# A change to a kernel

A Trainium2 kernel in Tile. Each change is traced through the code before it is run; then its result is given, and at the end why.

## The reference

~~~python
import numpy as np
import jax
import jax.numpy as jnp
def _softmax(x, axis=-1):
    return jax.nn.softmax(x, axis=axis)
def _gelu(x):
    return jax.nn.gelu(x, approximate=True)
def _silu(x):
    return jax.nn.silu(x)
def _sigmoid(x):
    return jax.nn.sigmoid(x)
def _layernorm(x, axis=-1, eps=1e-5):
    m = jnp.mean(x, axis=axis, keepdims=True)
    v = jnp.var(x, axis=axis, keepdims=True)
    return (x - m) / jnp.sqrt(v + eps)
def _scatter_add(tgt, idx, src, axis=0):
    return tgt.at[idx].add(src)
def _segment_sum(src, seg, n):
    return jax.ops.segment_sum(src, seg, n)
kernel_name = 'mk_adj_ffn_d1_adj_256_a23c91'
def setup_inputs(seed: int = 0):
    np.random.seed(seed)
    _w = jnp.asarray
    def _rec_inputs():
        import jax
        import jax.numpy as jnp
        _gk = jax.random.key(seed)
        x = -0.000929 + 1 * jax.random.normal(jax.random.fold_in(_gk, 1), (4096, 256), jnp.float32)
        _w = (1.0 + jnp.arange(4096, dtype=jnp.float32)) ** -0.5
        _w = _w / _w.mean()
        _pij = jnp.clip(0.0078125 * _w[:, None] * _w[None, :], 0.0, 1.0)
        _a = jax.random.uniform(jax.random.fold_in(_gk, 2), (4096, 4096)) < _pij
        adj = _a.astype(jnp.int32)
        return x, adj
    x, adj = _rec_inputs()
    def _L0_gnn_setup():
        import jax, jax.numpy as jnp
        import numpy as np
        N, IN_DIM, OUT_DIM, HEADS = (4096, 256, 256, 4)
        HEAD_DIM = OUT_DIM // HEADS
        NEG_INF = -9000000000000000.0
        LN_EPS = 1e-05
        key = jax.random.key(seed)
        ks = jax.random.split(key, 8)
        x = jax.random.normal(ks[0], (N, IN_DIM), dtype=jnp.float32)
        adj = jax.random.randint(ks[1], (N, N), 0, 2, dtype=jnp.int32)
        W = jax.random.normal(ks[2], (HEADS, IN_DIM, HEAD_DIM), dtype=jnp.float32) * (1.0 / np.sqrt(IN_DIM))
        a1 = jax.random.normal(ks[3], (HEADS, HEAD_DIM), dtype=jnp.float32) * (1.0 / np.sqrt(2 * HEAD_DIM))
        a2 = jax.random.normal(ks[4], (HEADS, HEAD_DIM), dtype=jnp.float32) * (1.0 / np.sqrt(2 * HEAD_DIM))
        Wr = jax.random.normal(ks[5], (IN_DIM, OUT_DIM), dtype=jnp.float32) * (1.0 / np.sqrt(IN_DIM))
        br = jax.random.normal(ks[6], (OUT_DIM,), dtype=jnp.float32) * 0.01
        gamma = jnp.ones((OUT_DIM,), dtype=jnp.float32)
        beta = jnp.zeros((OUT_DIM,), dtype=jnp.float32)
        return {'x': x, 'adj': adj, 'W': W, 'a1': a1, 'a2': a2, 'Wr': Wr, 'br': br, 'gamma': gamma, 'beta': beta}
    _L0_gnn_all = _L0_gnn_setup()
    _L0_gnn_in = {k: v for k, v in _L0_gnn_all.items() if k in ('W', 'a1', 'a2', 'Wr', 'br', 'gamma', 'beta', )}
    del _L0_gnn_all
    def _L0_ffn_setup():
        import jax, jax.numpy as jnp
        import numpy as np
        TOP_K = 2
        key = jax.random.key(seed)
        ks = jax.random.split(key, 4)
        B, L, D, H, E = (8, 4096, 256, 1024, 8)
        s = 0.02
        return {'x': jax.random.normal(ks[0], (B, L, D), jnp.float32), 'Wg': jax.random.normal(ks[1], (D, E), jnp.float32) * s, 'bg': jnp.zeros((E,), jnp.float32), 'W1': jax.random.normal(ks[2], (E, D, H), jnp.float32) * s, 'b1': jnp.zeros((E, H), jnp.float32), 'W2': jax.random.normal(ks[3], (E, H, D), jnp.float32) * s, 'b2': jnp.zeros((E, D), jnp.float32)}
    _L0_ffn_all = _L0_ffn_setup()
    _L0_ffn_in = {k: v for k, v in _L0_ffn_all.items() if k in ('Wg', 'bg', 'W1', 'b1', 'W2', 'b2', )}
    del _L0_ffn_all
    return {
        "x": x,
        "adj": adj,
        "L0_gnn_W": _L0_gnn_in["W"],
        "L0_gnn_a1": _L0_gnn_in["a1"],
        "L0_gnn_a2": _L0_gnn_in["a2"],
        "L0_gnn_Wr": _L0_gnn_in["Wr"],
        "L0_gnn_br": _L0_gnn_in["br"],
        "L0_gnn_gamma": _L0_gnn_in["gamma"],
        "L0_gnn_beta": _L0_gnn_in["beta"],
        "L0_ffn_Wg": _L0_ffn_in["Wg"],
        "L0_ffn_bg": _L0_ffn_in["bg"],
        "L0_ffn_W1": _L0_ffn_in["W1"],
        "L0_ffn_b1": _L0_ffn_in["b1"],
        "L0_ffn_W2": _L0_ffn_in["W2"],
        "L0_ffn_b2": _L0_ffn_in["b2"],
    }
def reference(x, adj, L0_gnn_W, L0_gnn_a1, L0_gnn_a2, L0_gnn_Wr, L0_gnn_br, L0_gnn_gamma, L0_gnn_beta, L0_ffn_Wg, L0_ffn_bg, L0_ffn_W1, L0_ffn_b1, L0_ffn_W2, L0_ffn_b2):
    import jax
    import jax.numpy as jnp
    def _L0_gnn_ref(x, adj, W, a1, a2, Wr, br, gamma, beta):
        import jax, jax.numpy as jnp
        import numpy as np
        N, IN_DIM, OUT_DIM, HEADS = (4096, 256, 256, 4)
        HEAD_DIM = OUT_DIM // HEADS
        NEG_INF = -9000000000000000.0
        LN_EPS = 1e-05
        h = jnp.einsum('nd,hdk->hnk', x, W)
        s_col = jnp.einsum('hnk,hk->hn', h, a1)
        s_row = jnp.einsum('hnk,hk->hn', h, a2)
        e = jax.nn.leaky_relu(s_row[:, :, None] + s_col[:, None, :], negative_slope=0.2)
        e = jnp.where(adj[None, :, :] > 0, e, NEG_INF)
        att = jax.nn.softmax(e, axis=-1)
        h_prime = jnp.einsum('hij,hjk->hik', att, h)
        out = jnp.transpose(h_prime, (1, 0, 2)).reshape(N, OUT_DIM)
        residual = x @ Wr + br
        y = jax.nn.elu(out) + residual
        mu = jnp.mean(y, axis=-1, keepdims=True)
        var = jnp.var(y, axis=-1, keepdims=True)
        return gamma * (y - mu) / jnp.sqrt(var + LN_EPS) + beta
    def _L0_ffn_ref(x, Wg, bg, W1, b1, W2, b2):
        import jax, jax.numpy as jnp
        import numpy as np
        TOP_K = 2
        B, L, D = x.shape
        E = W1.shape[0]
        xf = x.reshape(-1, D)
        gate_logits = xf @ Wg + bg
        top_w, top_i = jax.lax.top_k(gate_logits, TOP_K)
        top_w = jax.nn.softmax(top_w, axis=-1)
        w_dense = jnp.sum(jax.nn.one_hot(top_i, E, dtype=xf.dtype) * top_w[..., None], axis=1)
        out = jnp.zeros_like(xf)
        for e in range(E):
            h = jax.nn.gelu(xf @ W1[e] + b1[e], approximate=False)
            out = out + w_dense[:, e:e + 1] * (h @ W2[e] + b2[e])
        return out.reshape(B, L, D)
    x = x + _L0_gnn_ref(_layernorm(x, axis=-1), adj, L0_gnn_W, L0_gnn_a1, L0_gnn_a2, L0_gnn_Wr, L0_gnn_br, L0_gnn_gamma, L0_gnn_beta)
    x = x + _L0_ffn_ref((_layernorm(x, axis=-1))[None], L0_ffn_Wg, L0_ffn_bg, L0_ffn_W1, L0_ffn_b1, L0_ffn_W2, L0_ffn_b2)[0]
    return x
~~~

## The kernel

This version passes the check below. Lines that stand in the diff are not repeated here, as marked.

~~~python
from contextlib import ExitStack
import concourse.bass as bass
import concourse.tile as tile
from concourse import bass_isa, mybir
from concourse._compat import with_exitstack
from concourse.bass import ts
from concourse.masks import make_identity
F32 = mybir.dt.float32
I32 = mybir.dt.int32
BF16 = mybir.dt.bfloat16
AF = mybir.ActivationFunctionType
OP = mybir.AluOpType
AX = mybir.AxisListType
PSUM = bass.MemoryType.PSUM
P = 128
EPS = 1e-5
# ... lines 17 to 22 stand in the diff
def gat_then_moe(
    ctx: ExitStack,
    tc: tile.TileContext,
    x: bass.AP,
    adjT: bass.AP,
    W: bass.AP,
    a1: bass.AP,
    a2: bass.AP,
    Wr: bass.AP,
    br: bass.AP,
    gamma: bass.AP,
    beta: bass.AP,
    Wg: bass.AP,
    bg: bass.AP,
    W1: bass.AP,
    b1: bass.AP,
    W2: bass.AP,
    b2: bass.AP,
    out: bass.AP,
):
    nc = tc.nc
    N, D = x.shape
    H, _, K = W.shape
    E, _, F = W1.shape
    NT = N // P
    DC = D // P
# ... lines 49 to 54 stand in the diff
    const = ctx.enter_context(tc.tile_pool(name="const", bufs=1))
    small = ctx.enter_context(tc.tile_pool(name="small", bufs=3))
    ident = const.tile([P, P], F32)
# ... lines 58 to 68 stand in the diff
        s = small.tile([P, n], F32, tag="s", name="s")
        nc.scalar.activation(s, v, AF.Sqrt)
        r = small.tile([P, n], F32, tag="r", name="r")
        nc.vector.reciprocal(r, s)
        q = small.tile([P, n], F32, tag="q", name="q")
        nc.vector.tensor_tensor(q, r, r, OP.mult)
        nc.vector.tensor_tensor(q, q, v, OP.mult)
        nc.vector.tensor_scalar(q, q, -0.5, 1.5, op0=OP.mult, op1=OP.add)
        nc.vector.tensor_tensor(r, r, q, OP.mult)
        return r
    def mean_rstd(src):
        mv = small.tile([P, TB, 2], F32, tag="mv", name="mv")
        for t in range(TB):
            st = small.tile([P, 6], F32, tag="st", name="st")
            nc.vector.bn_stats(st, src[:, t, :])
# ... lines 84 to 95 stand in the diff
                nc.tensor.transpose(pt[c][:, ts(t, P)], xn[:, ts(c, P)], ident)
        for c in range(DC):
            if c % 2 == 0:
                nc.scalar.copy(dst[:, c, ts(b, B)], pt[c])
            else:
                nc.vector.tensor_copy(dst[:, c, ts(b, B)], pt[c])
    with tc.tile_pool(name="gat", bufs=1) as gat:
        wall = gat.tile([P, DC, HK + H], F32)
        wr = gat.tile([P, DC, D], F32)
        a1b = gat.tile([P, HK], F32)
        a2b = gat.tile([P, HK], F32)
        gam = gat.tile([P, D], F32)
        bet = gat.tile([P, D], F32)
        brm = gat.tile([1, D], F32)
        for c in range(DC):
            nc.scalar.dma_start(
                wall[:, c, :HK].rearrange("p (h k) -> p h k", h=H),
                W[:, ts(c, P), :].rearrange("h p k -> p h k"),
            )
        nc.scalar.dma_start(a1b, over_partitions(a1, HK))
        nc.scalar.dma_start(a2b, over_partitions(a2, HK))
        nc.scalar.dma_start(wr, Wr.rearrange("(c p) d -> p c d", p=P))
        nc.scalar.dma_start(gam, over_partitions(gamma, D))
        nc.scalar.dma_start(bet, over_partitions(beta, D))
        nc.scalar.dma_start(brm, br.rearrange("(o d) -> o d", o=1))
        nc.vector.tensor_scalar(brm, brm, -1.0, None, op0=OP.add)
        wa2 = gat.tile([P, DC, H, P], F32)
        for c in range(DC):
            for ab, is_col in ((a1b, True), (a2b, False)):
                pr = small.tile([P, HK], F32, tag="pr", name="pr")
                nc.vector.tensor_tensor(pr, wall[:, c, :HK], ab, OP.mult)
                wa = small.tile([P, H], F32, tag="wa", name="wa")
                nc.vector.tensor_reduce(
                    wa, pr.rearrange("p (h k) -> p h k", h=H), AX.X, OP.add
                )
                if is_col:
                    nc.vector.tensor_copy(wall[:, c, HK:], wa)
                else:
                    nc.vector.tensor_copy(
                        wa2[:, c], wa.unsqueeze(2).to_broadcast([P, H, P])
                    )
        xnT = gat.tile([P, DC, N], F32)
        ha = gat.tile([P, NT, H, K1], F32)
        nc.gpsimd.memset(ha[:, :, :, K : K + 1], 1.0)
        sc = gat.tile([P, NT, H], F32)
        hbar = gat.tile([P, H, K], F32)
        flag = gat.tile([P, 1], I32)
        cmx = gat.tile([P, 2 * H], F32)
        eb = gat.tile([P, NT, H], F32)
        ed = gat.tile([P, NT, H], F32)
        with tc.tile_pool(name="prep", bufs=3) as prep, tc.tile_pool(
            name="prep_ps", bufs=2, space=PSUM
        ) as pps:
            mean_w = prep.tile([P, P], F32, bufs=1)
            nc.vector.memset(mean_w, 1.0 / N)
            pm = pps.tile([P, H, K], F32, bufs=1)
            for b in range(NB):
                norm_transposed(b, xnT, prep, pps)
                for t in range(b * TB, (b + 1) * TB):
                    ph = pps.tile([P, HK + H], F32)
                    for c in range(DC):
                        nc.tensor.matmul(
                            ph, xnT[:, c, ts(t, P)], wall[:, c, :],
                            start=(c == 0), stop=(c == DC - 1),
                        )
                    nc.scalar.copy(
                        ha[:, t, :, :K], ph[:, :HK].rearrange("p (h k) -> p h k", h=H)
                    )
                    nc.vector.tensor_copy(sc[:, t, :], ph[:, HK:])
                    nc.tensor.matmul(
                        pm, mean_w, ha[:, t, :, :K], start=(t == 0), stop=(t == NT - 1)
                    )
            nc.vector.tensor_copy(hbar, pm)
            ext = prep.tile([P, 2 * H], F32)
            nc.vector.tensor_reduce(
                ext[:, :H], sc.rearrange("p t h -> p h t"), AX.X, OP.max
            )
            nc.vector.tensor_reduce(
                ext[:, H:], sc.rearrange("p t h -> p h t"), AX.X, OP.min, negate=True
            )
            nc.gpsimd.partition_all_reduce(cmx, ext, P, bass_isa.ReduceOp.max)
            wide = prep.tile([P, H], F32)
            nc.vector.tensor_tensor(wide, cmx[:, :H], cmx[:, H:], OP.add)
            widest = prep.tile([P, 1], F32)
            nc.vector.tensor_reduce(widest, wide, AX.X, OP.max)
            nc.vector.tensor_scalar(flag, widest, SPREAD, None, op0=OP.is_gt)
            low = prep.tile([P, NT, H], F32)
            nc.vector.tensor_tensor(
                low, sc, cmx[:, :H].unsqueeze(1).to_broadcast([P, NT, H]), OP.subtract
            )
            nc.scalar.activation(eb, low, AF.Exp, scale=1.0 - SLOPE)
            nc.scalar.activation(ed, low, AF.Exp, scale=SLOPE)
        def load_adj(pool, b, g, bufs):
            at = pool.tile([P, TB, B], I32, tag="adj", name="adj", bufs=bufs)
            nc.sync.dma_start(
                at, adjT[ts(g, B), ts(b, B)].rearrange("(t p) i -> p t i", p=P)
            )
            return at
        def row_scores(b, psum, put):
            for h in range(H):
                pr = psum.tile([P, B], F32, tag="prow", name="prow", bufs=1)
                for c in range(DC):
                    nc.tensor.matmul(
                        pr, wa2[:, c, h, :], xnT[:, c, ts(b, B)],
                        start=(c == 0), stop=(c == DC - 1),
                    )
                put(h, pr)
        def attend(acc, w, j):
            for h in range(H):
                nc.tensor.matmul(
# ... lines 206 to 212 stand in the diff
                    nc.scalar.copy(u[:, h, :], acc[h])
                else:
                    nc.vector.tensor_copy(u[:, h, :], acc[h])
            yield
            raw = work.tile([P, TB, H, K1], F32, tag="raw", name="raw", bufs=1)
            for t in range(TB):
                pt = psum.tile([P, H, K1], F32, tag="ptr", name="ptr", bufs=2)
                for h in range(H):
                    nc.tensor.transpose(
                        pt[:, h, :], u[:, h, ts(t, P)], ident[:K1, :K1]
                    )
                nc.scalar.copy(raw[:, t], pt)
                if t % 2:
                    yield
            shape = [P, TB, H, K]
            none = small.tile([P, TB, H], F32, tag="none", name="none")
            nc.vector.tensor_scalar(none, raw[:, :, :, K], 0.0, None, op0=OP.is_equal)
            z = small.tile([P, TB, H], F32, tag="z", name="z")
            nc.vector.tensor_tensor(z, raw[:, :, :, K], none, OP.add)
            nc.vector.reciprocal(z, z)
            y = work.tile([P, TB, D], F32, tag="y", name="y")
            y4 = y.rearrange("p t (h k) -> p t h k", h=H)
            m = work.tile([P, TB, D], F32, tag="m", name="m", bufs=1)
            m4 = m.rearrange("p t (h k) -> p t h k", h=H)
            nc.vector.tensor_tensor(
                y4, raw[:, :, :, :K], z.unsqueeze(3).to_broadcast(shape), OP.mult
            )
            nc.gpsimd.tensor_tensor(
                m4,
                hbar.unsqueeze(1).to_broadcast(shape),
                none.unsqueeze(3).to_broadcast(shape),
                OP.mult,
            )
            nc.gpsimd.tensor_tensor(y, y, m, OP.add)
            nc.vector.tensor_scalar(m, y, 0.0, None, op0=OP.min)
            nc.scalar.activation(m, m, AF.Exp)
            nc.vector.scalar_tensor_tensor(y, y, 0.0, m, op0=OP.max, op1=OP.add)
            yield
            for t in range(0, TB, 2):
                pr = psum.tile([P, 2, D], F32, tag="pres", name="pres", bufs=1)
                for i in range(2):
                    for c in range(DC):
                        nc.tensor.matmul(
                            pr[:, i, :], xnT[:, c, ts(b * TB + t + i, P)], wr[:, c, :],
                            start=(c == 0), stop=False,
                        )
                    nc.tensor.matmul(pr[:, i, :], ones, brm, start=False, stop=True)
                nc.vector.tensor_tensor(y[:, t : t + 2, :], y[:, t : t + 2, :], pr, OP.add)
            yield
            mv, r = mean_rstd(y)
            for t in range(TB):
                nc.vector.tensor_scalar(
                    y[:, t, :], y[:, t, :], mv[:, t, 0:1], r[:, t : t + 1],
                    op0=OP.subtract, op1=OP.mult,
                )
# ... lines 268 to 275 stand in the diff
        )
        with tc.If(general > 0) as chosen:
            with tc.tile_pool(name="gen", bufs=2) as work, tc.tile_pool(
                name="gen_ps", bufs=1, space=PSUM
            ) as psum:
                full = [P, H, B]
                for b in range(NB):
                    rows = work.tile(full, F32, tag="rows", name="rows", bufs=1)
                    row_scores(b, psum, lambda h, pr: nc.scalar.copy(rows[:, h, :], pr))
                    top = work.tile(full, F32, tag="top", name="top", bufs=1)
                    nc.vector.memset(top, -BIG)
                    for j in range(NT):
                        if j % TB == 0:
                            at = load_adj(work, b, j // TB, 2)
                        off = work.tile([P, B], F32, tag="off", name="off")
                        nc.vector.tensor_scalar(
                            off, at[:, j % TB, :], 0.0, -BIG, op0=OP.is_le, op1=OP.mult
                        )
                        for h in range(H):
                            nc.vector.scalar_tensor_tensor(
                                top[:, h, :], off, sc[:, j, h : h + 1], top[:, h, :],
                                op0=OP.add, op1=OP.max,
                            )
                    mx = work.tile(full, F32, tag="mx", name="mx", bufs=1)
                    nc.gpsimd.partition_all_reduce(mx, top, P, bass_isa.ReduceOp.max)
                    nc.vector.tensor_tensor(mx, mx, rows, OP.add)
                    nc.vector.scalar_tensor_tensor(
                        mx, mx, SLOPE, mx, op0=OP.mult, op1=OP.max
                    )
                    acc = [
                        psum.tile([K1, B], F32, tag=f"acc{h}", name=f"acc{h}")
                        for h in range(H)
                    ]
                    for j in range(NT):
                        if j % TB == 0:
                            at = load_adj(work, b, j // TB, 2)
                        off = work.tile([P, B], F32, tag="off", name="off")
                        nc.vector.tensor_scalar(
                            off, at[:, j % TB, :], 0.0, -BIG, op0=OP.is_le, op1=OP.mult
                        )
                        w = work.tile(full, F32, tag="w", name="w")
                        for h in range(H):
                            nc.vector.tensor_scalar(
                                w[:, h, :], rows[:, h, :], sc[:, j, h : h + 1], None,
                                op0=OP.add,
                            )
                        nc.vector.scalar_tensor_tensor(
                            w, w, SLOPE, w, op0=OP.mult, op1=OP.max
                        )
                        nc.vector.tensor_tensor(w, w, mx, OP.subtract)
                        nc.vector.tensor_tensor(
                            w, w, off.unsqueeze(1).to_broadcast(full), OP.add
                        )
                        nc.scalar.activation(w, w, AF.Exp)
                        attend(acc, w, j)
                    for _ in finish_block(b, acc, work, psum):
                        pass
        with chosen.Else():
            with tc.tile_pool(name="sep", bufs=2) as work, tc.tile_pool(
                name="sep_ps", bufs=1, space=PSUM
            ) as psum:
                full = [P, H, B]
                def row_factors(b):
                    er = work.tile(full, F32, tag="er", name="er")
                    row_scores(
                        b, psum,
                        lambda h, pr: nc.vector.tensor_scalar(
                            er[:, h, :], pr, cmx[:, h : h + 1], 0.0,
                            op0=OP.add, op1=OP.max,
                        ),
                    )
                    nc.scalar.activation(er, er, AF.Exp, scale=SLOPE - 1.0)
                    return er
                def load_mask(b, g):
                    at = load_adj(work, b, g, 2)
                    am = work.tile([P, TB, B], BF16, tag="am", name="am")
                    nc.scalar.activation(am, at, AF.Relu)
                    nc.scalar.activation(am, am, AF.Sign)
                    return am
                def weigh(er, am, j):
                    w = work.tile(full, F32, tag="w", name="w", bufs=3)
                    for h in range(H):
                        nc.vector.scalar_tensor_tensor(
                            w[:, h, :], er[:, h, :], eb[:, j, h : h + 1], am[:, j % TB, :],
                            op0=OP.max, op1=OP.mult,
                        )
                    return w
                er = row_factors(0)
                for j in range(NT):
                    nc.gpsimd.tensor_tensor(
                        ha[:, j], ha[:, j],
                        ed[:, j, :].unsqueeze(2).to_broadcast([P, H, K1]), OP.mult,
                    )
                pending = None
                for b in range(NB):
                    acc = [
                        psum.tile([K1, B], F32, tag=f"acc{h}", name=f"acc{h}")
                        for h in range(H)
                    ]
                    later = None
                    for j in range(NT):
# ... lines 377 to 385 stand in the diff
                    next(pending)
                for _ in pending:
# ... lines 388 to 522 stand in the diff
    "L0_ffn_W2", "L0_ffn_b2",
]
def kernel(**inputs):
    import numpy as np
    import concourse.bacc as bacc
    from concourse.bass_utils import run_bass_kernel_spmd
    nc = bacc.Bacc("TRN2", target_bir_lowering=False, num_devices=1)
    arrays, args = {}, []
    for name in _INS:
        a = np.asarray(inputs[name])
        a = np.ascontiguousarray(a.T if name == "adj" else a)
        arrays[f"in_{name}"] = a
        args.append(
            nc.dram_tensor(f"in_{name}", a.shape, mybir.dt.from_np(a.dtype), kind="ExternalInput").ap()
        )
    args.append(nc.dram_tensor("out_0", inputs["x"].shape, F32, kind="ExternalOutput").ap())
    with tile.TileContext(nc) as tc:
        gat_then_moe(tc, *args)
    r = run_bass_kernel_spmd(nc, [arrays], core_ids=[0])
    return r.results[0]["out_0"]
~~~

## The check

Each version is built for the chip and then run in the instruction-level simulator with its race detector on. The run must end, and the outputs must be finite and agree with the reference within bounds. A version can fail by a data race, a semaphore race, a deadlock, NaN or inf, wrong values, a read of memory that it has not written, or a refusal by the build. The simulator fills memory that was never written with NaN and refuses most reads of bytes that still belong to an earlier tile. Tile gives a tile its slot at its first write; tiles of one tag take their slots in the order in which the code first writes them, while other ready work may be reordered; a deadlock over slots is found when the kernel is built.

## Change 1, to the kernel above

~~~diff
--- before.py
+++ after.py
@@ -17,6 +17,10 @@
 SLOPE = 0.2
 SPREAD = 40.0
 BIG = 1e30
+CH = 110
+NCH = 3
+TT = CH * NCH
+LIST = 13 * TT
 def over_partitions(vec, n):
     return bass.AP(tensor=vec.tensor, offset=vec.offset, ap=[[0, P], [1, n]])
 @with_exitstack
@@ -49,6 +53,9 @@
     FC = F // P
     B = 512
     NB = N // B
+    NTT = (2 * N + E * (TT - 1)) // TT
+    KT = LIST // TT
+    W_1, W_2, ID, FIRST, RW = D, D + 1, D + 2, D + 3, D + 4
     TB = B // P
     K1 = K + 1
     HK = H * K
@@ -58,11 +65,30 @@
     make_identity(nc, ident)
     ones = const.tile([1, P], F32)
     nc.vector.memset(ones, 1.0)
-    xs = const.tile([P, NT, D], F32)
-    for b in range(NB):
-        nc.sync.dma_start(
-            xs[:, ts(b, TB), :], x[ts(b, B), :].rearrange("(t p) d -> p t d", p=P)
-        )
+    lists = nc.dram_tensor("lists", [E * LIST, RW], F32, kind="Internal").ap()
+    total = nc.dram_tensor("total", [N + P, D], F32, kind="Internal").ap()
+    wg = const.tile([P, DC, E], F32)
+    nc.scalar.dma_start(wg, Wg.rearrange("(c p) e -> p c e", p=P))
+    bgb = const.tile([P, E], F32)
+    nc.scalar.dma_start(bgb, over_partitions(bg, E))
+    def numbers(name, shape, pattern, base=0, step=0):
+        t = const.tile(shape, F32, name=name)
+        nc.gpsimd.iota(
+            t, pattern=pattern, base=base, channel_multiplier=step,
+            allow_small_or_imprecise_dtypes=True,
+        )
+        return t
+    order = numbers("order", [P, E], [[-1, E]], base=E)
+    token = numbers("token", [P, NT], [[P, NT]], step=1)
+    filled = numbers("filled", [P, E], [[LIST, E]])
+    starts = numbers("starts", [P, E], [[LIST, E]])
+    ahead = numbers("ahead", [P, P], [[1, P]], step=-1)
+    before = const.tile([P, P], BF16)
+    nc.vector.tensor_scalar(before, ahead, 0.0, None, op0=OP.is_gt)
+    all1 = const.tile([P, P], BF16)
+    nc.vector.memset(all1, 1.0)
+    def rows_of(mat, b):
+        return mat[ts(b, B), :].rearrange("(t p) d -> p t d", p=P)
     def rstd_of(var, n):
         v = small.tile([P, n], F32, tag="v", name="v")
         nc.vector.tensor_scalar(v, var, EPS, None, op0=OP.add)
@@ -84,12 +110,14 @@
             nc.vector.bn_aggr(mv[:, t, :], st)
         return mv, rstd_of(mv[:, :, 1], TB)
     def norm_transposed(b, dst, work, psum):
-        mv, r = mean_rstd(xs[:, ts(b, TB), :])
+        xb = work.tile([P, TB, D], F32, tag="xb", name="xb")
+        nc.sync.dma_start(xb, rows_of(x, b))
+        mv, r = mean_rstd(xb)
         pt = [psum.tile([P, B], F32, tag=f"pt{c}", name=f"pt{c}") for c in range(DC)]
         for t in range(TB):
             xn = work.tile([P, D], F32, tag="xn", name="xn")
             nc.vector.tensor_scalar(
-                xn, xs[:, b * TB + t, :], mv[:, t, 0:1], r[:, t : t + 1],
+                xn, xb[:, t, :], mv[:, t, 0:1], r[:, t : t + 1],
                 op0=OP.subtract, op1=OP.mult,
             )
             for c in range(DC):
@@ -206,7 +234,95 @@
                     acc[h], ha[:, j, h, :], w[:, h, :],
                     start=(j == 0), stop=(j == NT - 1),
                 )
+        def route_block(b, y, work, psum):
+            mv, r = mean_rstd(y)
+            xe = work.tile([P, TB, RW], F32, tag="xe", name="xe")
+            for t in range(TB):
+                nc.vector.tensor_scalar(
+                    xe[:, t, :D], y[:, t, :], mv[:, t, 0:1], r[:, t : t + 1],
+                    op0=OP.subtract, op1=OP.mult,
+                )
+            yield
+            xT = work.tile([P, DC, B], F32, tag="xT", name="xT", bufs=1)
+            for c in range(DC):
+                pt = psum.tile([P, B], F32, tag="ptr", name="ptx", bufs=2)
+                for t in range(TB):
+                    nc.tensor.transpose(pt[:, ts(t, P)], xe[:, t, ts(c, P)], ident)
+                nc.scalar.copy(xT[:, c, :], pt)
+            yield
+            pg = psum.tile([P, TB, E], F32, tag="pres", name="pg", bufs=1)
+            for t in range(TB):
+                for c in range(DC):
+                    nc.tensor.matmul(
+                        pg[:, t, :], xT[:, c, ts(t, P)], wg[:, c, :],
+                        start=(c == 0), stop=(c == DC - 1),
+                    )
+            full = [P, TB, E]
+            lg = small.tile(full, F32, tag="lg", name="lg")
+            nc.vector.tensor_tensor(lg, pg, bgb.unsqueeze(1).to_broadcast(full), OP.add)
+            yield
+            oh = small.tile([P, 2, TB, E], F32, tag="oh", name="oh")
+            m = small.tile([P, 2, TB], F32, tag="mm", name="mm")
+            for k in range(2):
+                nc.vector.tensor_reduce(m[:, k, :], lg, AX.X, OP.max)
+                o = oh[:, k]
+                nc.vector.tensor_tensor(
+                    o, lg, m[:, k, :].unsqueeze(2).to_broadcast(full), OP.is_equal
+                )
+                nc.vector.tensor_tensor(o, o, order.unsqueeze(1).to_broadcast(full), OP.mult)
+                f = small.tile([P, TB], F32, tag="first", name="first")
+                nc.vector.tensor_reduce(f, o, AX.X, OP.max)
+                nc.vector.tensor_tensor(
+                    o, o, f.unsqueeze(2).to_broadcast(full), OP.is_equal
+                )
+                if k == 0:
+                    nc.vector.tensor_copy(xe[:, :, FIRST], f)
+                    nc.vector.scalar_tensor_tensor(
+                        lg, o, -BIG, lg, op0=OP.mult, op1=OP.add
+                    )
+            d = small.tile([P, TB], F32, tag="d", name="d")
+            nc.vector.tensor_tensor(d, m[:, 1, :], m[:, 0, :], OP.subtract)
+            p2 = small.tile([P, TB], F32, tag="p2", name="p2")
+            nc.scalar.activation(p2, d, AF.Exp)
+            p1 = small.tile([P, TB], F32, tag="p1", name="p1")
+            nc.vector.tensor_scalar(p1, p2, 1.0, None, op0=OP.add)
+            nc.vector.reciprocal(p1, p1)
+            nc.vector.tensor_copy(xe[:, :, W_1], p1)
+            nc.vector.tensor_tensor(xe[:, :, W_2], p1, p2, OP.mult)
+            nc.vector.tensor_copy(xe[:, :, ID], token[:, ts(b, TB)])
+            yield
+            on = small.tile([P, TB + 1, E], BF16, tag="on", name="on")
+            nc.vector.tensor_tensor(on[:, :TB], oh[:, 0], oh[:, 1], OP.add)
+            nc.vector.memset(on[:, TB], 0.0)
+            pk = psum.tile([P, TB + 1, E], F32, tag="pres", name="pk", bufs=1)
+            nc.tensor.matmul(pk, before, on, start=True, stop=False)
+            for t in range(TB):
+                nc.tensor.matmul(
+                    pk[:, t + 1 :, :], all1,
+                    on[:, t : t + 1, :].to_broadcast([P, TB - t, E]),
+                    start=False, stop=(t == TB - 1),
+                )
+            rank = small.tile(full, F32, tag="rank", name="rank")
+            nc.vector.tensor_tensor(
+                rank, pk[:, :TB], filled.unsqueeze(1).to_broadcast(full), OP.add
+            )
+            nc.vector.tensor_tensor(filled, filled, pk[:, TB], OP.add)
+            nc.vector.tensor_tensor(
+                oh, oh, rank.unsqueeze(1).to_broadcast([P, 2, TB, E]), OP.mult
+            )
+            pos = small.tile([P, 2, TB], F32, tag="pos", name="pos")
+            nc.vector.tensor_reduce(pos, oh, AX.X, OP.add)
+            at = small.tile([P, 2, TB], I32, tag="at", name="at")
+            nc.vector.tensor_copy(at, pos)
+            for t in range(TB):
+                for k in range(2):
+                    nc.gpsimd.indirect_dma_start(
+                        lists, bass.IndirectOffsetOnAxis(ap=at[:, k, t : t + 1], axis=0),
+                        xe[:, t, :], None,
+                    )
         def finish_block(b, acc, work, psum):
+            xb = work.tile([P, TB, D], F32, tag="xb", name="xb", bufs=1)
+            nc.sync.dma_start(xb, rows_of(x, b))
             u = work.tile([K1, H, B], F32, tag="u", name="u", bufs=1)
             for h in range(H):
                 if h % 2 == 0:
@@ -268,8 +384,10 @@
             full = [P, TB, D]
             nc.gpsimd.tensor_tensor(y, y, gam.unsqueeze(1).to_broadcast(full), OP.mult)
             nc.gpsimd.tensor_tensor(y, y, bet.unsqueeze(1).to_broadcast(full), OP.add)
-            rows = xs[:, ts(b, TB), :]
-            nc.gpsimd.tensor_tensor(rows, rows, y, OP.add)
+            nc.gpsimd.tensor_tensor(y, y, xb, OP.add)
+            nc.sync.dma_start(rows_of(total, b), y)
+            yield
+            yield from route_block(b, y, work, psum)
         general = nc.values_load(
             flag[0:1, 0:1], min_val=0, max_val=1,
             skip_runtime_bounds_check_because="a comparison gives 0 or 1",
@@ -377,9 +495,9 @@
                         if j % TB == 0:
                             am = load_mask(b, j // TB)
                         attend(acc, weigh(er, am, j), j)
-                        if pending and j in (2, 5, 8, 11, 14, 17):
+                        if pending and j % 2 == 0 and j:
                             next(pending, None)
-                        if j == 20 and b + 1 < NB:
+                        if j == 25 and b + 1 < NB:
                             later = row_factors(b + 1)
                     er = later
                     pending = finish_block(b, acc, work, psum)
@@ -388,135 +506,190 @@
                     pass
     moe = ctx.enter_context(tc.tile_pool(name="moe", bufs=1))
     work = ctx.enter_context(tc.tile_pool(name="ffn", bufs=2))
-    def load_expert(e):
-        w1 = work.tile([P, DC, F], F32, tag="w1", name="w1")
-        nc.sync.dma_start(w1, W1[e].rearrange("(c p) f -> p c f", p=P))
-        w2 = work.tile([P, FC, D], F32, tag="w2", name="w2")
-        nc.sync.dma_start(w2, W2[e].rearrange("(c p) d -> p c d", p=P))
-        return w1, w2
-    experts = {0: load_expert(0)}
-    wg = moe.tile([P, DC, E], F32)
-    nc.scalar.dma_start(wg, Wg.rearrange("(c p) e -> p c e", p=P))
-    bgs = moe.tile([1, E], F32)
-    nc.scalar.dma_start(bgs, bg.rearrange("(o e) -> o e", o=1))
+    fps = ctx.enter_context(tc.tile_pool(name="ffn_ps", bufs=2, space=PSUM))
+    n = moe.tile([P, E], F32)
+    nc.vector.tensor_tensor(n, filled, starts, OP.subtract)
+    steps = numbers("steps", [P, KT], [[TT, KT]])
+    more = moe.tile([P, E, KT], F32)
+    nc.vector.tensor_tensor(
+        more, n.unsqueeze(2).to_broadcast([P, E, KT]),
+        steps.unsqueeze(1).to_broadcast([P, E, KT]), OP.is_gt,
+    )
+    tiles = moe.tile([P, E], F32)
+    nc.vector.tensor_reduce(tiles, more, AX.X, OP.add)
+    upto = moe.tile([P, E], F32)
+    nc.vector.tensor_copy(upto, tiles)
+    for e in range(1, E):
+        nc.vector.tensor_tensor(
+            upto[:, e : e + 1], upto[:, e : e + 1], upto[:, e - 1 : e], OP.add
+        )
+    wide = [P, NTT, E]
+    num = numbers("num", [P, NTT], [[1, NTT]])
+    past = moe.tile(wide, F32)
+    nc.vector.tensor_tensor(
+        past, upto.unsqueeze(1).to_broadcast(wide), num.unsqueeze(2).to_broadcast(wide),
+        OP.is_le,
+    )
+    expert = moe.tile([P, NTT], F32)
+    nc.vector.tensor_reduce(expert, past, AX.X, OP.add)
+    nc.vector.tensor_tensor(past, past, tiles.unsqueeze(1).to_broadcast(wide), OP.mult)
+    place = moe.tile([P, NTT], F32)
+    nc.vector.tensor_reduce(place, past, AX.X, OP.add)
+    nc.vector.tensor_tensor(place, num, place, OP.subtract)
+    nc.vector.tensor_scalar(place, place, float(TT), None, op0=OP.mult)
+    mark = moe.tile([P, NTT], F32)
+    nc.vector.tensor_scalar(mark, expert, -1.0, float(E), op0=OP.mult, op1=OP.add)
+    own = moe.tile(wide, F32)
+    nc.vector.tensor_tensor(
+        own, mark.unsqueeze(2).to_broadcast(wide), order.unsqueeze(1).to_broadcast(wide),
+        OP.is_equal,
+    )
+    nc.vector.tensor_tensor(past, own, n.unsqueeze(1).to_broadcast(wide), OP.mult)
+    rows = moe.tile([P, NTT], F32)
+    nc.vector.tensor_reduce(rows, past, AX.X, OP.add)
+    nc.vector.tensor_tensor(rows, rows, place, OP.subtract)
+    table = moe.tile([P, 2, NTT], F32)
+    nc.vector.tensor_scalar(table[:, 0], expert, float(E - 1), None, op0=OP.min)
+    nc.vector.scalar_tensor_tensor(
+        table[:, 1], table[:, 0], float(LIST), place, op0=OP.mult, op1=OP.add
+    )
+    nc.vector.tensor_scalar(
+        table[:, 1], table[:, 1], float(E * LIST - TT), None, op0=OP.min
+    )
+    itable = moe.tile([P, 2, NTT], I32)
+    nc.vector.tensor_copy(itable, table)
+    inside = numbers("inside", [CH, NCH], [[CH, NCH]], step=1)
+    spare = numbers("spare", [CH, 1], [[0, 1]], base=N, step=1)
+    zeros = moe.tile([CH, RW], F32)
+    nc.vector.memset(zeros, 0.0)
     b1r = moe.tile([E * FC, P], F32)
     nc.scalar.dma_start(b1r, b1.rearrange("e (c p) -> (e c) p", p=P))
     b2r = moe.tile([E * DC, P], F32)
     nc.scalar.dma_start(b2r, b2.rearrange("e (c p) -> (e c) p", p=P))
-    x2T = moe.tile([P, DC, N], F32)
-    accT = moe.tile([P, DC, N], F32)
-    gwT = moe.tile([E, N], F32)
-    b1T = moe.tile([P, E * FC], F32)
-    b2T = moe.tile([P, E * DC], F32)
-    pick = moe.tile([E, E, P], F32)
-    nc.vector.tensor_copy(pick, ident[:E, :E].unsqueeze(2).to_broadcast([E, E, P]))
-    order = moe.tile([P, E], F32)
-    nc.gpsimd.iota(
-        order, pattern=[[-1, E]], base=E, channel_multiplier=0,
-        allow_small_or_imprecise_dtypes=True,
+    pb = fps.tile([P, E * FC + E * DC], F32, tag="pt", name="pb")
+    nc.tensor.transpose(pb[:, : E * FC], b1r, ident[: E * FC, : E * FC])
+    nc.tensor.transpose(pb[:, E * FC :], b2r, ident[: E * DC, : E * DC])
+    bT = moe.tile([P, FC + DC, E], F32)
+    nc.vector.tensor_copy(
+        bT[:, :FC], pb[:, : E * FC].rearrange("p (e f) -> p f e", e=E)
     )
-    with tc.tile_pool(name="gate", bufs=2) as gate, tc.tile_pool(
-        name="gate_ps", bufs=2, space=PSUM
-    ) as gps:
-        pb = gps.tile([P, E * FC + E * DC], F32, tag="pg", name="pb")
-        nc.tensor.transpose(pb[:, : E * FC], b1r, ident[: E * FC, : E * FC])
-        nc.tensor.transpose(pb[:, E * FC :], b2r, ident[: E * DC, : E * DC])
-        nc.vector.tensor_copy(b1T, pb[:, : E * FC])
-        nc.vector.tensor_copy(b2T, pb[:, E * FC :])
-        lg = gate.tile([P, NT, E], F32, bufs=1)
-        for b in range(NB):
-            norm_transposed(b, x2T, gate, gps)
-            pg = gps.tile([P, TB, E], F32, tag="pg", name="pg")
-            for t in range(TB):
-                for c in range(DC):
-                    nc.tensor.matmul(
-                        pg[:, t, :], x2T[:, c, ts(b * TB + t, P)], wg[:, c, :],
-                        start=(c == 0), stop=False,
-                    )
-                nc.tensor.matmul(pg[:, t, :], ones, bgs, start=False, stop=True)
-            nc.scalar.copy(lg[:, ts(b, TB), :], pg)
-        full = [P, NT, E]
-        def best(tag):
-            m = gate.tile([P, NT], F32, tag=f"m{tag}", name=f"m{tag}", bufs=1)
-            nc.vector.tensor_reduce(m, lg, AX.X, OP.max)
-            oh = gate.tile(full, F32, tag=f"oh{tag}", name=f"oh{tag}", bufs=1)
-            nc.vector.tensor_tensor(oh, lg, m.unsqueeze(2).to_broadcast(full), OP.is_equal)
-            nc.vector.tensor_tensor(oh, oh, order.unsqueeze(1).to_broadcast(full), OP.mult)
-            f = gate.tile([P, NT], F32, tag="first", name="first")
-            nc.vector.tensor_reduce(f, oh, AX.X, OP.max)
-            nc.vector.tensor_tensor(oh, oh, f.unsqueeze(2).to_broadcast(full), OP.is_equal)
-            return m, oh
-        m1, oh1 = best(1)
-        nc.vector.scalar_tensor_tensor(lg, oh1, -BIG, lg, op0=OP.mult, op1=OP.add)
-        m2, oh2 = best(2)
-        d = gate.tile([P, NT], F32, bufs=1)
-        nc.vector.tensor_tensor(d, m2, m1, OP.subtract)
-        p2 = gate.tile([P, NT], F32, bufs=1)
-        nc.scalar.activation(p2, d, AF.Exp)
-        p1 = gate.tile([P, NT], F32, bufs=1)
-        nc.vector.tensor_scalar(p1, p2, 1.0, None, op0=OP.add)
-        nc.vector.reciprocal(p1, p1)
-        nc.vector.tensor_tensor(p2, p2, p1, OP.mult)
-        nc.vector.tensor_tensor(oh1, oh1, p1.unsqueeze(2).to_broadcast(full), OP.mult)
-        nc.vector.tensor_tensor(oh2, oh2, p2.unsqueeze(2).to_broadcast(full), OP.mult)
-        nc.vector.tensor_tensor(oh1, oh1, oh2, OP.add)
-        for b in range(NB):
-            pw = gps.tile([E, B], F32, tag="pg", name="pw")
-            for t in range(TB):
-                nc.tensor.transpose(pw[:, ts(t, P)], oh1[:, b * TB + t, :], ident)
-            nc.scalar.copy(gwT[:, ts(b, B)], pw)
-    fps = ctx.enter_context(tc.tile_pool(name="ffn_ps", bufs=2, space=PSUM))
-    def up(e, b):
-        hT = work.tile([P, FC, B], F32, tag="hT", name="hT")
+    nc.vector.tensor_copy(
+        bT[:, FC:], pb[:, E * FC :].rearrange("p (e f) -> p f e", e=E)
+    )
+    why = "the table holds nothing else"
+    def fetch(i):
+        e = nc.values_load(
+            itable[0:1, 0, i : i + 1], engines=[mybir.EngineType.SP],
+            min_val=0, max_val=E - 1, skip_runtime_bounds_check_because=why,
+        )
+        first = nc.values_load(
+            itable[0:1, 1, i : i + 1], engines=[mybir.EngineType.SP],
+            min_val=0, max_val=E * LIST - TT, skip_runtime_bounds_check_because=why,
+        )
+        xr = work.tile([CH, NCH, RW], F32, tag="xr", name="xr")
+        nc.sync.dma_start(
+            xr, lists[bass.ds(first, TT), :].rearrange("(c p) d -> p c d", p=CH)
+        )
+        w1 = work.tile([P, DC, F], F32, tag="w1", name="w1")
+        nc.sync.dma_start(w1, W1[bass.ds(e, 1)].rearrange("o (c p) f -> p (o c) f", p=P))
+        w2 = work.tile([P, FC, D], F32, tag="w2", name="w2")
+        nc.sync.dma_start(w2, W2[bass.ds(e, 1)].rearrange("o (c p) d -> p (o c) d", p=P))
+        spread = [P, FC + DC, E]
+        bo = work.tile(spread, F32, tag="bo", name="bo")
+        nc.vector.tensor_tensor(
+            bo, bT, own[:, i, :].unsqueeze(1).to_broadcast(spread), OP.mult
+        )
+        bias = work.tile([P, FC + DC], F32, tag="bias", name="bias", bufs=3)
+        nc.vector.tensor_reduce(bias, bo, AX.X, OP.add)
+        no = work.tile([CH, NCH], I32, tag="no", name="no")
+        nc.vector.tensor_scalar(
+            no, inside, rows[:CH, i : i + 1], None, op0=OP.is_ge
+        )
+        full = [CH, NCH, RW]
+        nc.vector.copy_predicated(
+            xr, no.unsqueeze(2).to_broadcast(full), zeros.unsqueeze(1).to_broadcast(full)
+        )
+        ids = work.tile([CH, NCH], I32, tag="ids", name="ids", bufs=4)
+        nc.vector.scalar_tensor_tensor(
+            ids, no, spare, xr[:, :, ID], op0=OP.mult, op1=OP.add
+        )
+        one = work.tile([CH, NCH], F32, tag="one", name="one")
+        nc.vector.scalar_tensor_tensor(
+            one, xr[:, :, FIRST], mark[:CH, i : i + 1], xr[:, :, W_1],
+            op0=OP.is_equal, op1=OP.mult,
+        )
+        share = work.tile([CH, NCH], F32, tag="share", name="share", bufs=4)
+        nc.vector.scalar_tensor_tensor(
+            share, xr[:, :, FIRST], mark[:CH, i : i + 1], xr[:, :, W_2],
+            op0=OP.not_equal, op1=OP.mult,
+        )
+        nc.vector.tensor_tensor(share, share, one, OP.add)
+        return xr, w1, w2, bias, ids, share
+    def turn(job):
+        xr = job[0]
+        xT = work.tile([P, DC, TT], F32, tag="xT", name="xT")
+        for c in range(DC):
+            pt = fps.tile([P, TT], F32, tag="pt", name="pt")
+            for k in range(NCH):
+                nc.tensor.transpose(
+                    pt[:, ts(k, CH)], xr[:, k, ts(c, P)], ident[:CH, :CH]
+                )
+            if c % 2 == 0:
+                nc.scalar.copy(xT[:, c, :], pt)
+            else:
+                nc.vector.tensor_copy(xT[:, c, :], pt)
+        return xT
+    def up(job, xT):
+        hT = work.tile([P, FC, TT], F32, tag="hT", name="hT")
         for f in range(FC):
-            ph = fps.tile([P, B], F32, tag="ph", name="ph", bufs=3)
+            ph = fps.tile([P, TT], F32, tag="ph", name="ph", bufs=3)
             for c in range(DC):
                 nc.tensor.matmul(
-                    ph, experts[e][0][:, c, ts(f, P)], x2T[:, c, ts(b, B)],
+                    ph, job[1][:, c, ts(f, P)], xT[:, c, :],
                     start=(c == 0), stop=(c == DC - 1),
                 )
-            i = e * FC + f
-            nc.scalar.activation(hT[:, f, :], ph, AF.Gelu, bias=b1T[:, i : i + 1])
+            nc.scalar.activation(hT[:, f, :], ph, AF.Gelu, bias=job[3][:, f : f + 1])
         return hT
-    def down(e, b, hT):
-        pw = fps.tile([P, B], F32, tag="pw", name="pwb", bufs=1)
-        nc.tensor.matmul(pw, pick[:, e, :], gwT[:, ts(b, B)], start=True, stop=True)
-        gw = work.tile([P, B], F32, tag="gw", name="gw")
-        nc.vector.tensor_copy(gw, pw)
+    def down(job, hT):
+        yT = work.tile([P, DC, TT], F32, tag="yT", name="yT")
         for c in range(DC):
-            py = fps.tile([P, B], F32, tag=f"py{c}", name=f"py{c}")
+            py = fps.tile([P, TT], F32, tag="py", name="py")
             for f in range(FC):
                 nc.tensor.matmul(
-                    py, experts[e][1][:, f, ts(c, P)], hT[:, f, :],
+                    py, job[2][:, f, ts(c, P)], hT[:, f, :],
                     start=(f == 0), stop=(f == FC - 1),
                 )
-            i = e * DC + c
-            to = accT[:, c, ts(b, B)]
-            part = to
-            if e:
-                part = work.tile([P, B], F32, tag="part", name="part")
-            nc.vector.scalar_tensor_tensor(
-                part, py, b2T[:, i : i + 1], gw, op0=OP.add, op1=OP.mult
-            )
-            if e:
-                nc.vector.tensor_tensor(to, to, part, OP.add)
-    def store(b):
-        for t in range(b * TB, (b + 1) * TB):
-            po = fps.tile([P, D], F32, tag="pw", name="po", bufs=1)
+            nc.vector.tensor_scalar(
+                yT[:, c, :], py, job[3][:, FC + c : FC + c + 1], None, op0=OP.add
+            )
+        return yT
+    def give(job, yT):
+        o = work.tile([CH, NCH, D], F32, tag="o", name="o")
+        for k in range(NCH):
+            po = fps.tile([CH, D], F32, tag="po", name="po", bufs=1)
             for c in range(DC):
-                nc.tensor.transpose(po[:, ts(c, P)], accT[:, c, ts(t, P)], ident)
-            o = work.tile([P, D], F32, tag="o", name="o")
-            nc.vector.tensor_tensor(o, po, xs[:, t, :], OP.add)
-            nc.sync.dma_start(out[ts(t, P), :], o)
-    steps = [(e, b) for e in range(E) for b in range(NB)]
-    waiting = up(*steps[0])
-    for i, (e, b) in enumerate(steps):
-        if b == 0 and e + 1 < E:
-            experts[e + 1] = load_expert(e + 1)
-        done, waiting = waiting, up(*steps[i + 1]) if i + 1 < len(steps) else None
-        down(e, b, done)
-        if e == E - 1:
-            store(b)
+                nc.tensor.transpose(po[:, ts(c, P)], yT[:, c, ts(k, CH)], ident)
+            nc.vector.tensor_scalar(
+                o[:, k, :], po, job[5][:, k : k + 1], None, op0=OP.mult
+            )
+            nc.gpsimd.indirect_dma_start(
+                total, bass.IndirectOffsetOnAxis(ap=job[4][:, k : k + 1], axis=0),
+                o[:, k, :], None, compute_op=OP.add,
+            )
+    job = fetch(0)
+    hT = up(job, turn(job))
+    late = None
+    for i in range(NTT):
+        nxt = fetch(i + 1) if i + 1 < NTT else None
+        if nxt:
+            xT = turn(nxt)
+        if late:
+            give(*late)
+        h2 = up(nxt, xT) if nxt else None
+        late = (job, down(job, hT))
+        job, hT = nxt, h2
+    give(*late)
+    nc.sync.dma_start(out, total[:N, :])
 _INS = [
     "x", "adj", "L0_gnn_W", "L0_gnn_a1", "L0_gnn_a2", "L0_gnn_Wr", "L0_gnn_br",
     "L0_gnn_gamma", "L0_gnn_beta", "L0_ffn_Wg", "L0_ffn_bg", "L0_ffn_W1", "L0_ffn_b1",
~~~

### Trace

1. The diff, hunk by hunk.
   - Constants: `CH`=110, `NCH`=3, `TT`=330, `LIST`=4290. Also `NTT`, `KT`=13 and column indices, with `RW`=260.
   - `xs` goes. DRAM scratch `lists` [34320,260] and `total` [4224,256] arrive, with const tiles `wg`, `bgb`, `order`, `token`, `filled`, `starts`, `ahead`, `before`, `all1`.
   - `norm_transposed` loads its own `xb`.
   - `route_block` is new: tags `xe`, `xT`, PSUM tags `ptr` and `pres`, small tags, and indirect writes to `lists`.
   - `finish_block` loads `xb`, stores `total`, then routes.
   - The stepping of `pending` changes; `row_factors` moves to j=25.
   - The MoE becomes 32 dynamic tiles: register loads, masked rows, and accumulating scatters into `total`.

2. Do the constants bound the worst case? One expert holds at most 4096 tokens, and 13*330=4290 covers that. `NTT` = (8192+8*329)//330 = 10824//330 = 32, the largest possible sum of ceil(n_e/330). Every index, up to 34320, is exact in fp32.

3. SBUF in the separable branch, in bytes.
   - `gat`: 33280 (`ha`) + 32768 (`xnT`) + 4096 + 2080 + 2048, plus six tiles of 1024, plus small ones: about 82000.
   - `sep`: er 16384, adj 16384, am 8192, w 24576, u 8192, xb 4096, raw 4160, y 8192, m 4096, xe 8320, xT 4096 = 106688.
   - const about 2400, small about 6700.
   - The sum is near 197800, under about 208 KiB. After `gat` closes, the FFN needs far less.

4. PSUM. The branches hold acc 4, prow 1, ptr 2, pres 1 = 8 banks; `ptx`, `pg` and `pk` reuse those tags, each within 2 KiB. FFN: pt 2, ph 3 (1320 bytes each), py 2, po 1 = 8. Eight are available.

5. Does the generator finish in time? Its yields are 1 after `u`, 2 in the transposes, 1 before and 1 after the residual, 1 after the `total` store, and 4 in `route_block`: 10. The first is taken by `next(pending)` at creation. Calls at j=2,4,...,20 use the other nine and the end. `row_factors` at j=25 comes later, and the next `xb` (bufs=1) is written after the old one's readers. No slot cycle appears.

6. Top-2. `order` is 8..1, so `o` equals its maximum at the first tied expert only. `FIRST` receives 8-e for k=0. Then `lg` drops by 1e30 at that place, and k=1 finds the second. Weights are 1/(1+p2) and p2/(1+p2), matching the softmax. `ID` is 128*t+p with t from `ts(b, TB)`, matching `"(t p) d -> p t d"`. All 260 columns of `xe` are written before the scatter: 0..255, W_1, W_2, ID, FIRST.

7. Ranks. `ahead[p,m]` = m-p, so `before` is 1 for p<m, a strict prefix. The start matmul covers all five blocks, block 4 being the memset zeros. For t=0 the `all1` matmul adds to blocks 1..4; for t=3 to block 4 only. Block 4 ends as the block total. Does the single start lose a sum? The Trainium skill's PSUM page says a write without `first_mm` adds where bits are set; the first matmul set all 40 columns. `stop` has no hardware effect by the same page. `filled` is read for `rank` before it grows, so positions are unique over blocks.

8. `pg` holds four groups in one bank, each starting after the previous closes. A later start clears bits and leaves data, so finished sums survive.

9. The tile table. `expert` counts prefixes at or below num; `place` is (num - earlier tiles)*330; `mark` = 8-expert, so `own` selects one expert. For a surplus tile expert=8, mark=0, `own` is empty and rows = -place ≤ 0, so every row is masked; the start is clamped to 33990. For real tiles the start is at most e*4290+3960, inside that expert's region.

10. Padding. `xr` loads 330 rows, and the last tile of an expert takes rows of `lists` never written, NaN in the simulator. Does NaN reach arithmetic? `copy_predicated(xr, no, zeros)` is traced before `ids`, `one`, `share` and `turn`, and selects rather than multiplies. `no` is 1 wherever inside ≥ rows, precisely the unwritten rows. Only the DMA carries the NaN. Its bytes lie in the declared tensor; the printed lines do not show whether a bare transfer is refused.

11. The accumulate. Masked rows get ids 4096+p, below 4224, and value 0*y=0 with y finite. `total[N:]` has no writer, so NaN+0 stays NaN there; `nc.sync.dma_start(out, total[:N, :])` leaves those rows out.

12. Duplicate indices in one DMA? The DMA page says a repeated accumulate target keeps one addend. Each call covers one column k: an expert's list names a token once, and the spare row differs by p. Across calls the same token may recur; the page requires waiting for the earlier semaphore. All calls name `total` as destination, and the framework orders accesses to a tracked tensor. Likewise the block stores precede the adds, and the adds precede the output copy. Reads of `lists` follow the scatters by the same dependency.

13. Lifetimes over the FFN loop. At i=5, fetch(6) takes the w1 and w2 slots of tile 4, whose `up` and `down` were issued in earlier trips. `give(4)` needs ids and share (bufs=4), and `down(5)` bias (bufs=3). hT 5 and 6 fill two slots; yT 4 is consumed before yT 6. At i=31, nxt is None and `give` runs for 30, then 31 at the end. No first write waits on a later reader.

14. Operands. GpSimd touches no PSUM. `"o (c p) f -> p (o c) f"` merges a size-1 dim. Transposes use `ident[:CH, :CH]` for 110 rows and the full `ident` on yT slices 110 wide: output [110,128]. Bias columns: `bT[:, :FC]` is (f,e), `FC + c` the second layer's; both match `own`. `numbers` gives each tile its own name, though not a tag; no printed line shows them sharing a slot.

15. Arithmetic, capacity, order and lifetimes hold. The riskiest accesses are the loads of unwritten `lists` rows, closed by `copy_predicated`, and the adds into unwritten spare rows of `total`, kept out by `total[:N, :]`. A refusal of those transfers as NaN is the remaining doubt; the forecast is a pass.

Verdict before the run: it passes the check (chance of passing: 66 in 100).

### Result

The version produced NaN or inf.

~~~text
NonfiniteError: lists has 82160 nan elements, 95.75757575757575%
~~~

## Trying a fix

Step 10 names it: one 330-row load, 85800 elements, is refused, since 82160 `lists` elements, 316 rows of 260, were never written; only 14 were. `copy_predicated` comes too late. Zeroing `lists` before the scatters covers every runtime start.

~~~diff
--- before.py
+++ after.py
@@ -88,4 +88,12 @@
     all1 = const.tile([P, P], BF16)
     nc.vector.memset(all1, 1.0)
+    with tc.tile_pool(name="blank", bufs=1) as blank:
+        empty = blank.tile([P, LIST // CH, RW], F32, name="empty")
+        nc.vector.memset(empty, 0.0)
+        for e in range(E):
+            nc.sync.dma_start(
+                lists[ts(e, LIST), :].rearrange("(p k) d -> p k d", p=CH), empty[:CH]
+            )
+        nc.sync.dma_start(total[N:, :], empty[:, 0, :D])
     def rows_of(mat, b):
         return mat[ts(b, B), :].rearrange("(t p) d -> p t d", p=P)
~~~

Eight stores of 110*39 rows cover all 34320 rows of `lists`, and one covers the 128 spare rows of `total`, so no load or accumulate meets NaN there. The 40560-byte tile lives in a pool closed before `gat` opens, so the branch total stays. The scatters must be ordered after these stores, which rests on the same DRAM tracking as the rest. Still unproven is the later part of the FFN, mainly the accumulating scatters and register loads. Chance of passing: 77 in 100.

The patched version passed the check.

The pass confirms that the refused `lists` reads are gone; `lists` and the spare rows now really hold written bytes. The patched version was not run on a chip. With the patch the scatters wait for stores over all 34320 rows, also those never read. The zeros in `total[N:]` rest on the check's text: by the Trainium skill's DMA page an accumulating DMA reads its destination, so those adds read rows that were not written.

## Why change 1 failed

The rule that decides the case comes from the check's own text: the simulator fills memory that was never written with NaN, and a load that reads such NaN fails the version. It applies at the load in `fetch`, whatever a later instruction masks. Before the change nothing was exposed: the MoE worked on dense tiles for all tokens, and no DRAM scratch was filled to a data-dependent length.

By the code, only the checker objects. On a chip stale bytes would enter `xr`, and `copy_predicated` would select zeros before `ids`, `one`, `share` and `turn` read it. The failing version was not run on a chip. By the same reading the patch changes no value that reaches `out`: it supplies the written bytes that the check demands.

The trace in hindsight. Step 10 found the rows and closed them with "Only the DMA carries the NaN", leaving a refusal open. The check's text settles it: the load in `fetch` is a read, and it stands before the mask. A partial last tile reads unwritten rows whenever an expert's count is not a multiple of 330. Step 15 kept this only as a doubt.

Step 10 also calls the masked rows "precisely the unwritten rows". That does not hold for surplus tiles, which start in expert 7's region, where rows that they mask may have been written. So the mask keeps its use in the patched version: it stops such a tile from adding expert 7's rows again.

The failing run stopped at `lists` and the patched version initialises both, so these runs do not test the adds into an unwritten `total[N:]`. The recounted sums of steps 3, 4 and 5 hold.

To carry over. When a change loads fixed-size tiles from a DRAM scratch filled to a data-dependent length, check that every row of the last and surplus tiles is written before the load; a mask after the DMA does not satisfy this checker.
